# A change to a kernel

A Trainium2 kernel in Tile. Each change is traced through the code before it is run; then its result is given, and at the end why.

## The inputs

From the reference program:

~~~python
kernel_name = 'mk_adaln_d2_jaxref_r8_4f40ed'
~~~

The reference program's inputs, by name, type and shape:

~~~text
L0_attn_x: float32 [16, 512, 128]
L0_attn_w_attn: float32 [128, 384]
L0_attn_w_proj: float32 [128, 128]
L0_ffn_W_r: float32 [128, 128]
L0_ffn_W_k: float32 [128, 128]
L0_ffn_W_v: float32 [128, 128]
L0_ffn_mu_r: float32 [128]
L0_ffn_mu_k: float32 [128]
L0_c: float32 [16, 128]
L0_wmod: float32 [128, 768]
L1_attn_Wq: float32 [128, 128]
L1_attn_Wk: float32 [128, 128]
L1_attn_Wv: float32 [128, 128]
L1_attn_Wg: float32 [128, 128]
L1_attn_Wo: float32 [128, 128]
L1_attn_gn_w: float32 [128]
L1_attn_gn_b: float32 [128]
L1_ffn_Wqkv: float32 [384, 128]
L1_ffn_bqkv: float32 [384]
L1_ffn_Wo: float32 [128, 128]
L1_ffn_bo: float32 [128]
L1_ffn_g1: float32 [128]
L1_ffn_be1: float32 [128]
L1_ffn_g2: float32 [128]
L1_ffn_be2: float32 [128]
L1_ffn_Wg: float32 [8, 128]
L1_ffn_W1: float32 [8, 128, 512]
L1_ffn_b1: float32 [8, 512]
L1_ffn_W2: float32 [8, 512, 128]
L1_ffn_b2: float32 [8, 128]
L1_c: float32 [16, 128]
L1_wmod: float32 [128, 768]
~~~

## The kernel

This version passes the check below. Parts that the changes do not touch are left out, as marked.

~~~python
import math
from contextlib import ExitStack
import numpy as np
import concourse.bass as bass
import concourse.tile as tile
from concourse import mybir
from concourse._compat import with_exitstack
from concourse.masks import make_identity
F32 = mybir.dt.float32
BF16 = mybir.dt.bfloat16
U32, I32 = mybir.dt.uint32, mybir.dt.int32
AF = mybir.ActivationFunctionType
ALU = mybir.AluOpType
AX = mybir.AxisListType
P = 128
B, T, C = 16, 512, 128
NH, HD = 16, 8
MH, MD = 4, 32
NE, DF = 8, 512
NFC = DF // P
NBLK = 16
CH = 32
NCH = T // CH
NG = T // P
NC = P // CH
HV = HD + 1
RG, RH = 4, 4
GRP = 8
DUO = 2 * B
WIDTH = 3
ND = P // DUO
LN_EPS = 1e-5
DEN_EPS = 1e-6
NEG = -1e30
TS = 2 * P
NSLOT = B * T // TS + NE - 1
REGION = B * T
R_X, R_G, R_RES, R_END = np.cumsum([0, C, C, C]).tolist()
E_W1, E_W2, E_NB1, E_OUT, E_END = np.cumsum([0, DF, DF, NFC, 1]).tolist()
NONE = 1e6
# ... lines 41 to 43 left out
NVEC = V_B1 + NE * NFC
NMOD = 7
A_C0, A_WMOD0, A_ATTN, A_PROJ, A_R, A_K, A_V, A_END = np.cumsum(
    [0, B, 6 * C, 3 * C, C, C, C, C]
).tolist()
# ... lines 49 to 54 left out
) = np.cumsum(
    [0, P, RH * HV, 4, CH, NE, P, 2 * T, 2 * T, P, 4 * NBLK, 1, T * B // TS, NE, NE]
).tolist()
def constants():
# ... lines 59 to 61 left out
    c[:, K_BLK : K_BLK + P] = r[:, None] // HD == r[None, :] // HD
    c[:, K_OWN : K_OWN + RH * HV] = r[:, None] % RH == np.arange(RH * HV)[None, :] // HV
    for n in range(2):
        c[:, K_PAIR + n] = r % RH // 2 == n
        c[:, K_PAIR + 2 + n] = r % 2 == n
    c[:, K_CAUSAL : K_CAUSAL + CH] = r[:, None] % CH <= np.arange(CH)[None, :]
    c[:, K_RANK : K_RANK + NE] = NE - np.arange(NE, dtype=f32)
    same = r[:, None] % DUO // B == r[None, :] % DUO // B
    c[:, K_MASK : K_MASK + P] = np.where(same, f32(0.0), f32(NEG))
    inv_freq = f32(1.0) / f32(10000.0) ** (np.arange(0, HD, 2, dtype=f32) / f32(HD))
    freqs = inv_freq[r % (RH * HD) // RH % (HD // 2)][:, None] * np.arange(T, dtype=f32)[None, :]
    head = r // (RH * HD) * RH + r % RH
    gamma = 1.0 - 2.0 ** (-5.0 - head.astype(np.float64))
    decay = gamma[:, None] ** (np.arange(T, dtype=np.float64) - T // 2)[None, :]
    for a, by in enumerate((decay * HD**-0.5, 1.0 / decay)):
        c[:, K_COS + a * T : K_COS + (a + 1) * T] = np.cos(freqs) * by
        c[:, K_SIN + a * T : K_SIN + (a + 1) * T] = np.sin(freqs) * by
# ... lines 79 to 86 left out
def queued(chains, apart, width):
    chains, running, begin, free = iter(chains), [], 0.0, 0.0
    until = dict.fromkeys("PVAG", 0.0)
    while True:
        while len(running) < width and (chain := next(chains, None)) is not None:
            running.append([max(begin, free), chain])
            begin = running[-1][0] + apart
        if not running:
# ... lines 95 to 102 left out
        for stage in took.split(";"):
            ends = []
            for part in stage.split("|"):
                engine, us = part[0], float(part[1:])
                ends.append(max(first[0], until.get(engine, 0.0)) + us)
                if engine in until:
                    until[engine] = ends[-1]
            first[0] = max(ends) + 0.1
def staggered(chains, apart):
    chains, running, step = iter(chains), [], 0
    while True:
        if step % apart == 0 and (chain := next(chains, None)) is not None:
            running.append(chain)
        if not running:
            return
        for chain in list(running):
            if next(chain, chain) is chain:
                running.remove(chain)
        step += 1
@with_exitstack
def tile_adaln(ctx: ExitStack, tc: tile.TileContext, x, wa, wb, vec, wex, const, out):
    nc = tc.nc
    mm = nc.tensor.matmul
    tt, ts = nc.vector.tensor_tensor, nc.vector.tensor_scalar
    stt = nc.vector.scalar_tensor_tensor
    cp = ctx.enter_context(tc.tile_pool(name="const", bufs=1))
    dp = ctx.enter_context(tc.tile_pool(name="dram", bufs=1, space=bass.MemoryType.DRAM))
    token_rows = dp.tile([B * T, R_END], F32, name="token_rows")
    h_rows = dp.tile([B * T, C], F32, name="h_rows")
    mod_rows = dp.tile([B, NMOD * C], F32, name="mod_rows")
    wa_sb = cp.tile([P, A_END], F32, name="wa_sb")
    vec_sb = cp.tile([P, NVEC], F32, name="vec_sb")
    con = cp.tile([P, K_END], F32, name="con")
    wb_sb = cp.tile([P, B_END], F32, name="wb_sb")
    nc.scalar.dma_start(out=wa_sb, in_=wa)
    nc.scalar.dma_start(out=con, in_=const)
    nc.scalar.dma_start(out=vec_sb, in_=vec)
    nc.scalar.dma_start(out=wb_sb, in_=wb)
    blocks = ExitStack()
    wk = blocks.enter_context(tc.tile_pool(name="work", bufs=1))
    rp = blocks.enter_context(tc.tile_pool(name="rec", bufs=1))
    p1 = blocks.enter_context(tc.tile_pool(name="ps1", bufs=2, space=bass.MemoryType.PSUM))
    def bank(b=0):
        return p1.tile([P, T], F32, tag=f"bank{b % WIDTH}", name="bank")
    def own(b, shape, tag, bufs=1):
        return wk.tile(shape, F32, tag=f"{tag}{b % WIDTH}", name=tag, bufs=bufs)
    def of_set(a, shape, tag):
        return wk.tile(shape, F32, tag=f"{tag}_{a}", name=tag, bufs=1)
    def work(tag, b, bufs=1):
        return own(b, [P, T], tag, bufs)
    free_sets, free_scores = [0, 1], [0]
    def taken(free):
        while not free:
            yield "D0.5"
        return free.pop(0)
    def loaded(b):
        t = own(b, [P, NG, C], "x")
        nc.sync.dma_start(out=t, in_=x[b].rearrange("(g p) c -> p g c", p=P))
        return t
    X = {b: loaded(b) for b in range(WIDTH)}
    def wcol(sb, at, n=C):
        return sb[:, at : at + n]
    def v(i):
        return vec_sb[:, i : i + 1]
    def groups(t):
        return t.rearrange("p (g m) -> p g m", m=P)
    ident = cp.tile([P, P], F32, name="ident")
    make_identity(nc, ident)
    blk = wcol(con, K_BLK)
    own_head = wcol(con, K_OWN, RH * HV)
    pair_k, pair_q = (
        [con[:, K_PAIR + 2 * a + n : K_PAIR + 2 * a + n + 1] for n in range(2)] for a in range(2)
    )
    causal = wcol(con, K_CAUSAL, CH)
    mask = wcol(con, K_MASK)
    lneps = cp.tile([P, 1], F32, name="lneps")
    nc.gpsimd.memset(lneps, LN_EPS)
    eps4 = cp.tile([P, NG], F32, name="eps4")
    nc.gpsimd.memset(eps4, LN_EPS)
    power = cp.tile([P, NG], F32, name="power")
    nc.gpsimd.memset(power, -0.5)
    avg = cp.tile([P, P], F32, name="avg")
    nc.gpsimd.memset(avg, 1.0 / C)
    cen = cp.tile([P, P], F32, name="cen")
    tt(cen, ident, avg, ALU.subtract)
    keep = rp.tile([P, RH * HV, NCH], F32, name="keep")
    nc.gpsimd.memset(keep, 1.0)
    nc.gpsimd.memset(keep[:, :, 0:1], 0.0)
    v_pairs, v_chunks, states, values, shifted, v_rows = [], [], [], [], [], []
    for n in range(2):
        t = rp.tile([P, NCH // 2, 2, NH // 2 * HV], F32, name=f"v_pairs{n}")
        nc.gpsimd.memset(t, 0.0)
        v_pairs.append(t)
        t = rp.tile([P, NG, NC, NH * HV], F32, name=f"v_chunks{n}")
        nc.vector.memset(t, 0.0)
        v_chunks.append(t)
        t = rp.tile([P, RG, RH * HV, NCH], F32, name=f"states{n}")
        nc.gpsimd.memset(t, 0.0)
        states.append(t)
        t = rp.tile([P, NG, NH, HV], F32, name=f"values{n}")
        nc.gpsimd.memset(t, 1.0)
        values.append(t)
        v_rows.append(dp.tile([T, NH * HV], F32, name=f"v_rows{n}"))
    for n in range(WIDTH):
        t = rp.tile([P, T + 1], F32, name=f"shifted{n}")
        nc.gpsimd.memset(t[:, 0:1], 0.0)
        shifted.append(t)
    wrot = cp.tile([P, 2, P], F32, name="wrot")
    wqk = wcol(wb_sb, B_Q, 2 * C).rearrange("p (n d) -> p n d", d=RH * HD)
    wrot_v = wrot.rearrange("p a (r d) -> p (a r) d", d=RH * HD)
    half = RH * HD // 2
    ts(wrot_v[:, :, 0:half], wqk[:, :, half:], -1.0, None, ALU.mult)
    nc.vector.tensor_copy(wrot_v[:, :, half:], wqk[:, :, 0:half])
    t_ps = bank()
    nc.tensor.transpose(t_ps[:, 0:C], wcol(wb_sb, B_V), ident)
    wvt = cp.tile([P, C], F32, name="wvt")
    nc.vector.tensor_copy(wvt, t_ps[:, 0:C])
    cen_h = cp.tile([P, P], F32, name="cen_h")
    ts(cen_h, blk, -1.0 / HD, None, ALU.mult)
    tt(cen_h, cen_h, ident, ALU.add)
    wv_ps = bank()
    mm(wv_ps[:, 0:C], lhsT=wvt, rhs=cen_h, start=True, stop=True)
    wv1 = cp.tile([P, C], F32, name="wv1")
    nc.vector.tensor_copy(wv1, wv_ps[:, 0:C])
    mu = vec_sb[:, V_MUR : V_MUK + 1]
    omu = cp.tile([P, 2], F32, name="omu")
    ts(omu, mu, -1.0, 1.0, ALU.mult, ALU.add)
    wmix = cp.tile([P, 2, 2, C], F32, name="wmix")
    for a, at in enumerate((A_R, A_K)):
        ts(wmix[:, a, 0], wcol(wa_sb, at), mu[:, a : a + 1], None, ALU.mult)
        ts(wmix[:, a, 1], wcol(wa_sb, at), omu[:, a : a + 1], None, ALU.mult)
    def modulation(sb, at_c, at_w, name):
        ct = sb[:, at_c : at_c + B]
        sg = cp.tile([P, B], F32, name=name + "_sg")
        nc.scalar.activation(sg, ct, AF.Sigmoid)
        tt(sg, sg, ct, ALU.mult)
        ps = bank()
        for i in range(6):
            mm(
                ps[:, i * B : (i + 1) * B],
                lhsT=sb[:, at_w + i * C : at_w + (i + 1) * C],
                rhs=sg,
                start=True,
                stop=True,
            )
        m = cp.tile([P, 6, B], F32, name=name)
        nc.vector.tensor_copy(m.rearrange("p i b -> p (i b)"), ps[:, : 6 * B])
        for i in (1, 4):
            ts(m[:, i, :], m[:, i, :], 1.0, None, ALU.add)
        for i in (2, 5):
            g = m[:, i, :]
            sign = cp.tile([P, B], F32, name=f"{name}_s{i}")
            ts(sign, g, 0.0, 2.0, ALU.is_ge, ALU.mult)
            ts(sign, sign, -1.0, None, ALU.add)
            size = cp.tile([P, B], F32, name=f"{name}_a{i}")
            stt(size, g, -1.0, g, ALU.mult, ALU.max)
            stt(g, size, 0.25, sign, ALU.max, ALU.mult)
        return m
    mod0 = modulation(wa_sb, A_C0, A_WMOD0, "mod0")
    mod1 = modulation(wb_sb, B_C1, B_WMOD1, "mod1")
    gbe2 = cp.tile([P, B], F32, name="gbe2")
    ts(gbe2, mod1[:, 5, :], v(V_BE2), None, ALU.mult)
    gg2 = cp.tile([P, B], F32, name="gg2")
    ts(gg2, mod1[:, 5, :], v(V_G2), None, ALU.mult)
    mod_sb = cp.tile([B, NMOD, C], F32, name="mod_sb")
    of_entry = (mod0[:, 2], mod0[:, 5], mod1[:, 2], gbe2, gg2, mod1[:, 4], mod1[:, 3])
    for n0 in (0, 4):
        ps = bank()
        some = of_entry[n0 : n0 + 4]
        for n, m in enumerate(some):
            nc.tensor.transpose(ps[0:B, n * C : (n + 1) * C], m, ident)
        nc.vector.tensor_copy(
            mod_sb[:, n0 : n0 + len(some)].rearrange("s n c -> s (n c)"), ps[0:B, 0 : len(some) * C]
        )
    nc.sync.dma_start(out=mod_rows, in_=mod_sb.rearrange("s n c -> s (n c)"))
    wend = cp.tile([P, 3, C], F32, name="wend")
    nc.vector.tensor_copy(wend[:, 0], wcol(wa_sb, A_PROJ))
    ts(wend[:, 1], wcol(wa_sb, A_V), 0.5, None, ALU.mult)
    ts(wend[:, 2], wcol(wb_sb, B_O), 0.5, None, ALU.mult)
    def apart(group, inst):
        tc.declare_no_dep(inst, group=group, reason="rows of different tokens")
        tc.add_to_no_dep_group(group, inst)
    def normed(b, xn):
        st = own(b, [P, NG, 6], "st")
        mv = own(b, [P, NG, 2], "mv")
        for g in range(NG):
            nc.vector.bn_stats(st[:, g, :], X[b][:, g, :])
        for g in range(NG):
            nc.vector.bn_aggr(mv[:, g, :], st[:, g, :])
        yield "V1.9"
        rs = own(b, [P, NG], "rs")
        nc.gpsimd.tensor_tensor(rs, mv[:, :, 1], eps4, ALU.add)
        nc.gpsimd.tensor_tensor(rs, rs, power, ALU.pow)
        yield "G1.3"
        for g in range(NG):
            ts(
                xn[:, g, :],
                X[b][:, g, :],
                mv[:, g, 0:1],
                rs[:, g : g + 1],
                ALU.subtract,
                ALU.mult,
            )
        yield "V1.5"
    def turned(xn, b, m, i, dst):
        ps = bank(b)
        for g in range(NG):
            nc.tensor.transpose(groups(ps)[:, g, :], xn[:, g, :], ident)
        yield "P0.9"
        nc.scalar.activation(
            dst, ps, AF.Identity, bias=m[:, i, b : b + 1], scale=m[:, i + 1, b : b + 1]
        )
        yield "A0.8"
    def norm(b, m, i, dst):
        xn = groups(work("q", b))
        yield from normed(b, xn)
        yield from turned(xn, b, m, i, dst)
    by_time = token_rows.rearrange("(s g p) k -> s p g k", s=B, p=P)
    def gated_weights(b):
        w = own(b, [P, NMOD, C], "gated")
        nc.sync.dma_start(
            out=w.rearrange("p n c -> p (n c)"),
            in_=mod_rows[b : b + 1, :].to_broadcast([P, NMOD * C]),
        )
        return w
    def closing_weights(b, w):
        nc.gpsimd.tensor_tensor(w[:, 0:3], w[:, 0:3], wend, ALU.mult)
        nc.sync.dma_start(
            out=by_time[b, :, :, R_G:R_RES],
            in_=w[:, 4:5].to_broadcast([P, NG, C]),
        )
    def by_token(ps, src, w):
        for g in range(NG):
            mm(
                groups(ps)[:, g, :],
                lhsT=groups(src)[:, g, :],
                rhs=w,
                start=True,
                stop=True,
            )
    def spread_values(b, h, wv):
        a = yield from taken(free_sets)
        vt, vp, vc, vr = values[a], v_pairs[a], v_chunks[a], v_rows[a]
        v_ps = bank(b)
        by_token(v_ps, h, wv)
        yield "P1.0"
        nc.scalar.copy(
            vt.rearrange("p g n k -> p (g n) k")[:, :, 0:HD],
            v_ps.rearrange("p (n d) -> p n d", d=HD),
        )
        rows = vt.rearrange("p g n k -> p g (n k)")
        nc.sync.dma_start(out=vr.rearrange("(g p) k -> p g k", p=P), in_=rows)
        for c in range(NC):
            at = slice(c * CH, (c + 1) * CH)
            nc.sync.dma_start(out=vc[at, :, c], in_=rows[at])
        half = NH // 2 * HV
        by_half = vr.rearrange("(a n s) k -> a s n k", a=2, s=CH)
        for n in range(2):
            for m in range(2):
                at = (2 * n + m) * CH
                nc.sync.dma_start(
                    out=vp[at : at + CH, :, m], in_=by_half[n, :, :, m * half : (m + 1) * half]
                )
        return a
    def masked(a, q, k):
        both = []
        for n, (src, pair) in enumerate(((k, pair_k), (q, pair_q))):
            t = of_set(a, [P, NCH, 2, CH], "kq"[n] + "p")
            for m in range(2):
                nc.scalar.activation(
                    t[:, :, m, :], src.rearrange("p (n s) -> p n s", s=CH), AF.Copy, scale=pair[m]
                )
            both.append(t)
        return both
    def attended(b, own_set, q, k):
        vp, vc = v_pairs[own_set], v_chunks[own_set]
        kp, qp = masked(own_set, q, k)
        kt_ps = bank(b)
        for g in range(NG):
            nc.tensor.transpose(groups(kt_ps)[:, g, :], groups(k)[:, g, :], ident)
        yield "A2.9|P0.7"
        kt = work("h", b)
        nc.vector.tensor_copy(kt, kt_ps)
        yield "V0.7"
        sc = of_set(own_set, [P, RG, 2, NC, 2, CH], "sc")
        added = of_set(own_set, [P, RH * HV, NCH], "added")
        for rr in range(2):
            yield from taken(free_scores)
            s_ps = p1.tile([P, 2, T], F32, tag="scores", name="scores", bufs=1)
            for n in range(2):
                for c in range(NC):
                    for r in range(2):
                        for a in range(2):
                            rows = slice((2 * rr + r) * 32, (2 * rr + r + 1) * 32)
                            ch = (2 * a + n) * NC + c
                            at = (n * NC + c) * 2 * CH
                            mm(
                                s_ps[a * 64 : (a + 1) * 64, r, at : at + 2 * CH],
                                lhsT=kp[rows, ch].rearrange("p m s -> p (m s)"),
                                rhs=qp[rows, ch].rearrange("p m s -> p (m s)"),
                                start=True,
                                stop=True,
                            )
                yield "V0.7|P0.9" if rr and n == 0 else "P0.9"
            tt(
                sc[:, 2 * rr : 2 * rr + 2].rearrange("p r n c m t -> p (r n c m) t"),
                s_ps.rearrange("p r (n t) -> p (r n) t", t=CH),
                causal.unsqueeze(1).to_broadcast([P, 2 * T // CH, CH]),
                ALU.mult,
            )
            free_scores.append(0)
            d_ps = bank(b)
            for g in range(2):
                for r in range(RG):
                    n0 = g * NC * RH * HV
                    mm(
                        d_ps[r * 32 : (r + 1) * 32, n0 : n0 + NC * RH * HV],
                        lhsT=groups(kt)[:, 2 * rr + g, r * 32 : (r + 1) * 32],
                        rhs=vc[:, 2 * rr + g].rearrange("p c (m k) -> p (c m) k", m=2)[
                            :, :, r * 2 * HV : (r + 1) * 2 * HV
                        ],
                        start=True,
                        stop=True,
                    )
                yield "P0.5" if g else "V1.2|P0.5"
            tt(
                added.rearrange("p j c -> p c j")[:, 2 * rr * NC : 2 * (rr + 1) * NC, :],
                d_ps[:, 0 : 2 * NC * RH * HV].rearrange("p (c j) -> p c j", j=RH * HV),
                own_head.unsqueeze(1).to_broadcast([P, 2 * NC, RH * HV]),
                ALU.mult,
            )
        inc = of_set(own_set, [P, RH * HV, NCH], "inc")
        nc.vector.tensor_tensor_scan(
            inc.rearrange("p j n -> p (j n)"),
            keep.rearrange("p j n -> p (j n)"),
            added.rearrange("p j n -> p (j n)"),
            0.0,
            ALU.mult,
            ALU.add,
        )
        state = states[own_set]
        for r in range(RG):
            rows = slice(r * 32, (r + 1) * 32)
            copy = nc.gpsimd.tensor_copy if r % 2 else nc.scalar.copy
            copy(state[rows, r], inc[rows])
        o_ps = [bank(b), bank(b)]
        for n in range(2):
            for r in range(RG):
                for m in range(2):
                    for c in range(NC):
                        for a in range(2):
                            k0 = (r * 2 + m) * HV
                            mm(
                                o_ps[a][c * CH : (c + 1) * CH, 0 : 2 * NH * HV].rearrange(
                                    "p (n r x m k) -> p n r m x k", n=2, r=RG, x=2, m=2
                                )[:, n, r, m],
                                lhsT=sc[a * 64 : (a + 1) * 64, r, n, c, m],
                                rhs=vp[a * 64 : (a + 1) * 64, n * NC + c, :, k0 : k0 + HV],
                                start=n == 0 and r == 0 and m == 0,
                                stop=False,
                                skip_group_check=True,
                            )
                yield "P0.5" if n or r else "V2.2|A1.5|G1.6|P0.5"
        for n in range(2):
            for c in range(NC):
                for a in range(2):
                    ch = (2 * a + n) * NC + c
                    if ch:
                        mm(
                            o_ps[a][c * CH : (c + 1) * CH, n * NH * HV : (n + 1) * NH * HV],
                            lhsT=q[:, ch * CH : (ch + 1) * CH],
                            rhs=state[:, :, :, ch - 1].rearrange("p r j -> p (r j)"),
                            start=False,
                            stop=n == 1,
                            skip_group_check=True,
                        )
            yield "P1.5"
        free_sets.append(own_set)
        return [o[:, 0 : 2 * NH * HV].rearrange("p (n k) -> p n k", k=HV) for o in o_ps]
    def closed(b, y, w, finish):
        y_ps = bank(b)
        for g in range(NG):
            nc.tensor.transpose(groups(y_ps)[:, g, :], groups(y)[:, g, :], ident)
        yield "P0.7"
        yt = work("h", b)
        yield from finish(yt, y_ps)
        pr = bank(b)
        by_token(pr, yt, w)
        yield "P1.1"
        xb = X[b].rearrange("p g c -> p (g c)")
        tt(xb, xb, pr, ALU.add)
        yield "V0.8"
    def linear_attention(b):
        if b >= WIDTH:
            X[b] = loaded(b)
        w = gated_weights(b)
        yield "D3.0"
        h = work("h", b)
        yield from norm(b, mod0, 0, h)
        own_set = yield from spread_values(b, h, wcol(wa_sb, A_ATTN + 2 * C))
        qk_ps = [bank(b), bank(b)]
        for a in range(2):
            mm(qk_ps[a], lhsT=wcol(wa_sb, A_ATTN + a * C), rhs=h, start=True, stop=True)
        yield "A0.6|P1.9"
        qk = []
        for a in range(2):
            ex = work("ex", b)
            nc.scalar.activation(ex, qk_ps[a], AF.Relu, scale=-1.0)
            nc.scalar.activation(ex, ex, AF.Exp, scale=-1.0)
            t = work("qk"[a], b)
            stt(t, qk_ps[a], 0.0, ex, ALU.max, ALU.add)
            qk.append(t)
            yield "A1.3;V0.8"
        closing_weights(b, w)
        halves = yield from attended(b, own_set, *qk)
        y = work("ex", b)
        for a, o in enumerate(halves):
            rd = own(b, [P, 2 * NH], "rd", bufs=2)
            ts(rd, o[:, :, HD], DEN_EPS, None, ALU.add)
            nc.vector.reciprocal(rd, rd)
            tt(
                y[:, a * 2 * C : (a + 1) * 2 * C].rearrange("p (n d) -> p n d", d=HD),
                o[:, :, 0:HD],
                rd.unsqueeze(2).to_broadcast([P, 2 * NH, HD]),
                ALU.mult,
            )
            yield "V1.0"
        def finish(yt, y_ps):
            nc.scalar.copy(yt, y_ps)
            yield "A0.6"
        yield from closed(b, y, w[:, 0], finish)
        return w
    def channel_mix(b, w):
        hs = shifted[b % WIDTH]
        yield from norm(b, mod0, 3, hs[:, 1 : T + 1])
        r_ps = bank(b)
        for g in range(NG):
            for late in range(2):
                mm(
                    groups(r_ps)[:, g, :],
                    lhsT=hs[:, 1 - late + g * P : 1 - late + (g + 1) * P],
                    rhs=wmix[:, 0, late],
                    start=late == 0,
                    stop=late == 1,
                )
        yield "P2.0"
        k_ps = bank(b)
        for late in range(2):
            mm(
                k_ps,
                lhsT=wmix[:, 1, late],
                rhs=hs[:, 1 - late : 1 - late + T],
                start=late == 0,
                stop=late == 1,
            )
        yield "P1.9"
        th = work("th", b)
        nc.scalar.activation(th, r_ps, AF.Tanh, scale=0.5)
        ka = work("h", b)
        nc.scalar.activation(ka, k_ps, AF.Relu)
        nc.scalar.activation(ka, ka, AF.Square)
        yield "A1.9"
        vp = bank(b)
        by_token(vp, ka, w[:, 1])
        yield "P1.1"
        stt(th, th, 1.0, vp, ALU.add, ALU.mult)
        yield "V0.8"
        xb = X[b].rearrange("p g c -> p (g c)")
        nc.gpsimd.tensor_tensor(xb, xb, th, ALU.add)
        yield "G1.3"
    def retention(b, w):
        h = work("h", b)
        yield from norm(b, mod1, 0, h)
        own_set = yield from spread_values(b, h, wv1)
        qk = []
        for a in range(2):
            ps = bank(b)
            mm(ps, lhsT=wcol(wb_sb, B_Q + a * C), rhs=h, start=True, stop=True)
            rot_ps = bank(b)
            mm(rot_ps, lhsT=wrot[:, a, :], rhs=h, start=True, stop=True)
            yield "G1.1|P1.9"
            t, rot = work("qk"[a], b), work("ex", b)
            tt(t, ps, wcol(con, K_COS + a * T, T), ALU.mult)
            tt(rot, rot_ps, wcol(con, K_SIN + a * T, T), ALU.mult)
            yield "V1.4"
            nc.gpsimd.tensor_tensor(t, t, rot, ALU.add)
            qk.append(t)
        g_ps = bank(b)
        mm(g_ps, lhsT=wcol(wb_sb, B_G), rhs=h, start=True, stop=True)
        yield "G1.1|P1.0"
        gate = work("th", b)
        nc.scalar.activation(gate, g_ps, AF.Tanh, scale=0.5)
        yield "A0.7"
        stt(gate, gate, 1.0, g_ps, ALU.add, ALU.mult)
        yield "V0.8"
        halves = yield from attended(b, own_set, *qk)
        y = work("ex", b)
        for a, o in enumerate(halves):
            yv = y[:, a * 2 * C : (a + 1) * 2 * C].rearrange("p (n d) -> p n d", d=HD)
            rd = own(b, [P, 2 * NH], "rd", bufs=2)
            nc.scalar.activation(yv, o[:, :, 0:HD], AF.Square)
            nc.vector.tensor_reduce(rd, yv, AX.X, ALU.add)
            nc.scalar.activation(rd, rd, AF.Sqrt, bias=lneps, scale=1.0 / HD)
            nc.vector.reciprocal(rd, rd)
            tt(yv, o[:, :, 0:HD], rd.unsqueeze(2).to_broadcast([P, 2 * NH, HD]), ALU.mult)
            yield "A0.4;V0.4;A0.3;V0.6"
        def finish(yt, y_ps):
            nc.scalar.activation(yt, y_ps, AF.Identity, bias=v(V_GNB), scale=v(V_GNW))
            yield "A0.8"
            tt(yt, yt, gate, ALU.mult)
            yield "V0.7"
        yield from closed(b, y, w[:, 2], finish)
    def both_layers(b):
        w = yield from linear_attention(b)
        yield from channel_mix(b, w)
        yield from retention(b, w)
        res, xn = work("ex", b), groups(work("q", b))
        nc.gpsimd.tensor_tensor(
            groups(res), X[b], w[:, 3].unsqueeze(1).to_broadcast([P, NG, C]), ALU.add
        )
        nc.sync.dma_start(out=by_time[b, :, :, R_RES:R_END], in_=groups(res))
        yield from normed(b, xn)
        for n, op in ((5, ALU.mult), (6, ALU.add)):
            nc.gpsimd.tensor_tensor(xn, xn, w[:, n : n + 1].to_broadcast([P, NG, C]), op)
        nc.sync.dma_start(out=h_rows.rearrange("(s g p) c -> s p g c", s=B, p=P)[b], in_=xn)
    queued((both_layers(b) for b in range(B)), 40.0, WIDTH)
    blocks.close()
    psum = ExitStack()
    wk = psum.enter_context(tc.tile_pool(name="work2", bufs=2))
    p1 = psum.enter_context(tc.tile_pool(name="ps1b", bufs=7, space=bass.MemoryType.PSUM))
    def bank(b=0):
        return p1.tile([P, T], F32, tag="bank", name="bank")
    def work(tag, bufs=2):
        return wk.tile([P, T], F32, tag=tag, name=tag, bufs=bufs)
    def work2(tag, bufs=2):
        return wk.tile([P, 2, T], F32, tag=tag, name=tag, bufs=bufs)
    ep = ctx.enter_context(tc.tile_pool(name="experts", bufs=1, side="right"))
    order = dp.tile([NE * REGION, 1], F32, name="order")
    none = ep.tile([P, NE * REGION // P], F32, name="none")
# ... lines 642 to 645 left out
    ex = ep.tile([P, NE, E_END], F32, name="ex")
    nc.sync.dma_start(out=ex[:, :, 0 : E_NB1], in_=wex)
    nc.vector.tensor_scalar(
        ex[:, :, E_NB1 : E_OUT],
        vec_sb[:, V_B1 : V_B1 + NE * NFC].rearrange("p (e f) -> p e f", f=NFC),
        -1.0,
# ... lines 652 to 655 left out
    for e in range(NE):
        for f in range(NFC):
            mm(
                eo[:, e : e + 1],
                lhsT=ex[:, e, E_W2 + f * C : E_W2 + (f + 1) * C],
                rhs=v(V_B1 + e * NFC + f),
                start=f == 0,
                stop=f == NFC - 1,
            )
    nc.vector.tensor_tensor(
        ex[:, :, E_OUT], eo[:, 0:NE], vec_sb[:, V_B2 : V_B2 + NE], ALU.add
    )
    wg = ep.tile([P, NE], F32, name="wg")
    nc.vector.tensor_scalar(wg, wcol(wb_sb, B_GATE, NE), v(V_G1), None, ALU.mult)
    wg_ps = bank()
    mm(wg_ps[:, 0:NE], lhsT=cen, rhs=wg, start=True, stop=True)
    mm(
        wg_ps[:, NE : 2 * NE],
        lhsT=v(V_BE1).to_broadcast([P, P]),
        rhs=wcol(wb_sb, B_GATE, NE),
        start=True,
        stop=True,
    )
    wgc = ep.tile([P, 2, NE], F32, name="wgc")
    nc.vector.tensor_copy(wgc.rearrange("p a e -> p (a e)"), wg_ps[:, 0 : 2 * NE])
    tri = ep.tile([P, P], BF16, name="tri")
    nc.vector.tensor_copy(tri, wcol(con, K_TRI))
    ones = ep.tile([P, P], BF16, name="ones")
    nc.gpsimd.memset(ones, 1.0)
    cnt = ep.tile([P, NE, 5], F32, name="cnt")
    nc.vector.tensor_copy(cnt[:, :, 0], wcol(con, K_REG, NE))
    keep5 = ep.tile([P, NE, 5], F32, name="keep5")
    nc.gpsimd.memset(keep5, 1.0)
    nc.gpsimd.memset(keep5[:, :, 0:1], 0.0)
    few_ps = p1.tile([P, 2, 2, P], F32, tag="few", name="few_ps", bufs=1)
    k_own, att_own = [], []
    for n in range(2):
        t = wk.tile([P, 4 * ND, MH, DUO], F32, name=f"k_own{n}", bufs=1)
        nc.gpsimd.memset(t, 0.0)
        k_own.append(t)
        t = wk.tile([P, 4 * MH, ND, DUO], F32, name=f"att_own{n}", bufs=1)
        nc.vector.memset(t, 0.0)
        att_own.append(t)
    def duos(t):
        return t.rearrange("p (n m) -> p n m", m=DUO)
    def attention(i, h):
        rows = work("rows")
        for g in range(4):
            nc.sync.dma_start(out=groups(rows)[:, g, :], in_=h_group[:, :, 4 * i + g, :])
        yield "D3.0"
        h_ps = bank()
        for g in range(4):
            nc.tensor.transpose(groups(h_ps)[:, g, :], groups(rows)[:, g, :], ident)
        yield "P0.7"
        nc.scalar.copy(h, h_ps)
        yield "A0.6"
        qk_ps = [bank(), bank()]
        for a in range(2):
            mm(qk_ps[a], lhsT=wcol(wb_sb, B_QKV + a * C), rhs=h, start=True, stop=True)
        yield "P1.9"
        q = work("q")
        nc.scalar.activation(q, qk_ps[0], AF.Identity, bias=v(V_BQ))
        ko, ao = k_own[i % 2], att_own[i % 2]
        for n in range(MH):
            rows = slice(n * MD, (n + 1) * MD)
            src = duos(qk_ps[1])[rows]
            if n % 2:
                ts(ko[rows, :, n], src, vec_sb[rows, V_BK : V_BK + 1], None, ALU.add)
            else:
                nc.scalar.activation(
                    ko[rows, :, n], src, AF.Identity, bias=vec_sb[rows, V_BK : V_BK + 1]
                )
        v_ps = bank()
        for g in range(4):
            mm(
                v_ps[:, g * P : (g + 1) * P],
                lhsT=h[:, g * P : (g + 1) * P],
                rhs=wcol(wb_sb, B_QKV + 2 * C),
                start=True,
                stop=True,
            )
        yield "P1.1|A2.1|V1.5"
        vt = work("vt")
        nc.scalar.copy(vt, v_ps)
        s_ps = bank()
        for g in range(4):
            for d in range(ND):
                t0 = g * P + d * DUO
                mm(
                    s_ps[d * DUO : (d + 1) * DUO, g * P : (g + 1) * P],
                    lhsT=q[:, t0 : t0 + DUO],
# ... lines 747 to 749 left out
                )
        yield "A0.6|P1.9"
        sc = work("sc")
        stt(
            groups(sc),
            groups(s_ps),
            1.0 / math.sqrt(MD),
            mask.unsqueeze(1).to_broadcast([P, 4, P]),
# ... lines 758 to 760 left out
        top = wk.tile([P, MH * 4], F32, tag="top", name="top")
        nc.vector.tensor_reduce(top, duos(sc), AX.X, ALU.max)
        yield "V1.4"
        nc.gpsimd.tensor_tensor(
            duos(sc), duos(sc), top.unsqueeze(2).to_broadcast([P, MH * 4, DUO]), ALU.subtract
        )
        yield "G1.1"
        nc.scalar.activation(sc, sc, AF.Exp)
        yield "A0.7"
        tot = wk.tile([P, MH * 4], F32, tag="tot", name="tot")
        nc.vector.tensor_reduce(tot, duos(sc), AX.X, ALU.add)
        nc.vector.reciprocal(tot, tot)
        yield "V1.0"
        nc.gpsimd.tensor_tensor(
            duos(sc), duos(sc), tot.unsqueeze(2).to_broadcast([P, MH * 4, DUO]), ALU.mult
        )
        yield "G1.1"
        att = work("att")
        nc.vector.transpose(att, sc)
        yield "V0.7"
        for d in range(ND):
            rows = slice(d * DUO, (d + 1) * DUO)
            nc.scalar.copy(ao[rows, :, d], duos(att)[rows])
        yield "A2.6"
        ot_ps = bank()
        for g in range(4):
            for n in range(MH):
                v0 = g * P + n * MD
                mm(
                    ot_ps[n * MD : (n + 1) * MD, g * P : (g + 1) * P],
                    lhsT=vt[:, v0 : v0 + MD],
# ... lines 792 to 794 left out
                )
        yield "P1.7"
        o = work("o")
        nc.scalar.activation(o, ot_ps, AF.Identity, bias=v(V_BV))
        yield "A0.7"
        pr_ps = bank()
        mm(pr_ps, lhsT=wcol(wb_sb, B_O2), rhs=o, start=True, stop=True)
        yield "P1.0"
        stt(h, pr_ps, v(V_BO), h, ALU.add, ALU.add)
        yield "V0.8"
    def small(shape, tag, dtype=F32):
        return wk.tile(shape, dtype, tag=tag, name=tag)
    def stats(pool, src, n, tag):
        st = pool.tile([P, n, 6], F32, tag=tag + "_st", name="st", bufs=3)
        mv = pool.tile([P, n, 2], F32, tag=tag + "_mv", name="mv", bufs=3)
# ... lines 810 to 814 left out
        rs = pool.tile([P, n], F32, tag=tag + "_rs", name="rs", bufs=3)
# ... lines 816 to 819 left out
    def route(i, r):
# ... lines 821 to 824 left out
        for g in range(4):
            mm(
                lg[:, g * NE : (g + 1) * NE],
                lhsT=r[:, g * P : (g + 1) * P],
# ... lines 829 to 831 left out
            )
        yield "P1.6"
        st = small([P, 4, 6], "r_st")
        mv = small([P, 4, 2], "r_mv")
# ... lines 836 to 842 left out
        nc.gpsimd.tensor_tensor(rs, rs, power, ALU.pow)
        yield "G1.3"
        off = small([P, 4], "r_off")
        stt(off, mv[:, :, 0], -1.0, rs, ALU.mult, ALU.mult)
        yield "V0.2"
        row = work("row")
        for g in range(4):
            nc.scalar.activation(
# ... lines 851 to 870 left out
        nc.vector.tensor_reduce(top, eq, AX.X, ALU.max)
        yield "A1.6|V0.6"
        nc.vector.tensor_tensor(
            eq, eq, top.unsqueeze(2).to_broadcast([P, 4, NE]), ALU.is_equal
        )
        nc.vector.tensor_tensor(
            eq, eq, wcol(con, K_RANK, NE).unsqueeze(1).to_broadcast([P, 4, NE]), ALU.mult
        )
        first = small([P, 4], "first")
        nc.vector.tensor_reduce(first, eq, AX.X, ALU.max)
        yield "V0.6"
        nc.vector.tensor_tensor(
            eq, eq, first.unsqueeze(2).to_broadcast([P, 4, NE]), ALU.is_equal
        )
        hot = small([P, 4, NE], "hot", BF16)
        nc.vector.tensor_copy(hot, eq)
        yield "V0.5"
        pos_ps = few_ps[:, i % 2, 1]
        hot_f = hot.rearrange("p g e -> p (g e)")
        mm(pos_ps[:, 0 : 4 * NE], lhsT=tri, rhs=hot_f, start=True, stop=True)
        mm(pos_ps[:, 4 * NE : 8 * NE], lhsT=ones, rhs=hot_f, start=True, stop=True)
        yield "P0.3"
        nc.vector.tensor_copy(
            cnt[:, :, 1:5], pos_ps[:, 4 * NE : 8 * NE].rearrange("p (g e) -> p e g", e=NE)
# ... lines 895 to 904 left out
        nc.vector.tensor_copy(cnt[:, :, 0], cum[:, :, 4])
        yield "V0.9"
        pos = small([P, 4, NE], "pos")
        nc.vector.tensor_tensor(
# ... lines 909 to 916 left out
        idx = wk.tile([P, 4], U32, tag="idx", name="idx", bufs=8)
        nc.vector.tensor_copy(idx, to)
        yield "V0.7"
        for g in range(4):
            put = nc.gpsimd.indirect_dma_start(
# ... lines 922 to 926 left out
            apart("order", put.ins)
            yield "G1.2"
    def attend_and_route(i):
        h = work("hb", 6)
        yield from attention(i, h)
        yield from route(i, h)
    queued((attend_and_route(i) for i in range(NBLK)), 11.0, 6)
    psum.close()
    tp = ctx.enter_context(tc.tile_pool(name="tiles", bufs=1))
    sp = ctx.enter_context(tc.tile_pool(name="ps", bufs=2, space=bass.MemoryType.PSUM))
    def table(shape, name, dtype=F32):
        return tp.tile(shape, dtype, name=name)
    count = table([P, NE], "count")
    tt(count, cnt[:, :, 0], wcol(con, K_REG, NE), ALU.subtract)
    nfill = T * B // TS
    fill = table([P, NE, nfill], "fill")
    tt(
        fill,
        count.unsqueeze(2).to_broadcast([P, NE, nfill]),
        wcol(con, K_FILL, nfill).unsqueeze(1).to_broadcast([P, NE, nfill]),
        ALU.is_gt,
    )
    tiles = table([P, NE], "tiles")
# ... lines 950 to 954 left out
    start = table([P, NE], "start")
    tt(start, upto, tiles, ALU.subtract)
    slot_n = con[:, K_ROW : K_ROW + 1]
    ind = table([P, NE], "ind")
    ts(ind, start, slot_n, None, ALU.is_le)
    tmp = table([P, NE], "tmp")
    ts(tmp, upto, slot_n, None, ALU.is_gt)
# ... lines 962 to 985 left out
    turn_ps = sp.tile([P, 2, 2, TS], F32, tag="turn", name="turn_ps", bufs=1)
    out_ps = sp.tile([P, 2, TS], F32, tag="out", name="out_ps", bufs=1)
# ... lines 988 to 1001 left out
    def expert_tile(s):
        x_in = tp.tile([P, 2, R_END], F32, tag="x_in", name="x_in", bufs=6)
# ... lines 1004 to 1012 left out
        w = tp.tile([P, E_END], F32, tag="w", name="w", bufs=4)
# ... lines 1014 to 1019 left out
        y = tp.tile([P, TS], F32, tag="y", name="y", bufs=4)
        nc.scalar.activation(y, x_ps, AF.Identity, bias=v(V_BE1), scale=v(V_G1))
        yield
        h_ps = sp.tile([P, NFC, TS], F32, tag="h_ps", name="h_ps")
# ... lines 1024 to 1032 left out
        hid = tp.tile([P, NFC, TS], F32, tag="hid", name="hid", bufs=3)
        tt(hid, h_ps, w[:, E_NB1:E_OUT].unsqueeze(2).to_broadcast([P, NFC, TS]), ALU.max)
        yield
        o_ps = out_ps[:, s % 2]
# ... lines 1037 to 1045 left out
        acc = tp.tile([P, TS], F32, tag="acc", name="acc", bufs=3)
# ... lines 1047 to 1053 left out
        off = tp.tile([P, 2], F32, tag="off", name="off", bufs=3)
        stt(off, mv[:, :, 0], -1.0, rs, ALU.mult, ALU.mult)
        yield
        z = tp.tile([P, 2, C], F32, tag="z", name="z", bufs=4)
# ... lines 1058 to 1080 left out
def kernel(**inputs):
# ... lines 1082 to 1084 left out
    def packed(*columns):
        return np.ascontiguousarray(np.concatenate(columns, axis=1))
# ... lines 1087 to 1149 left out
    args = [
        nc.dram_tensor(
# ... lines 1152 to 1155 left out
    args.append(nc.dram_tensor("out_x", (B, T, C), F32, kind="ExternalOutput").ap())
# ... lines 1157 to 1163 left out
~~~

## The check

Each version is built for the chip and then run in the instruction-level simulator with its race detector on. The run must end, and the outputs must be finite and agree with the reference within bounds. A version can fail by a data race, a semaphore race, a deadlock, NaN or inf, wrong values, a read of memory that it has not written, or a refusal by the build. The simulator fills memory that was never written with NaN and refuses most reads of bytes that still belong to an earlier tile. Tile gives a tile its slot at its first write; tiles of one tag take their slots in the order in which the code first writes them, while other ready work may be reordered; a deadlock over slots is found when the kernel is built. The race detector takes semaphore waits and drains, with what follows from them, as order. Queue order serves between TensorE's matmuls and transposes, except in the row-tile case below; on another engine it does not order a compute instruction's write after an earlier compute instruction's read, whatever the distance. It also counts as data races, when nothing orders them, two engines on one PSUM bank and 32-partition quadrant, reads included; two matmuls from different row tiles of one tiling mode into one bank and quadrant; and two Pool instructions in which different Q7 cores both read or both write the same 16 partitions, the cores being counted from each operand's start partition. A wait on an engine's compute instruction covers its earlier compute instructions. Most reads of SBUF or PSUM bytes last written under another tensor's name are refused, padding included.

## Change 1, to the kernel above

~~~diff
--- before.py
+++ after.py
@@ -188,7 +188,7 @@
     keep = rp.tile([P, RH * HV, NCH], F32, name="keep")
     nc.gpsimd.memset(keep, 1.0)
     nc.gpsimd.memset(keep[:, :, 0:1], 0.0)
-    v_pairs, v_chunks, states, values, shifted, v_rows = [], [], [], [], [], []
+    v_pairs, v_chunks, values, shifted, v_rows = [], [], [], [], []
     for n in range(2):
         t = rp.tile([P, NCH // 2, 2, NH // 2 * HV], F32, name=f"v_pairs{n}")
         nc.gpsimd.memset(t, 0.0)
@@ -196,9 +196,6 @@
         t = rp.tile([P, NG, NC, NH * HV], F32, name=f"v_chunks{n}")
         nc.vector.memset(t, 0.0)
         v_chunks.append(t)
-        t = rp.tile([P, RG, RH * HV, NCH], F32, name=f"states{n}")
-        nc.gpsimd.memset(t, 0.0)
-        states.append(t)
         t = rp.tile([P, NG, NH, HV], F32, name=f"values{n}")
         nc.gpsimd.memset(t, 1.0)
         values.append(t)
@@ -440,43 +437,40 @@
             ALU.mult,
             ALU.add,
         )
-        state = states[own_set]
-        for r in range(RG):
-            rows = slice(r * 32, (r + 1) * 32)
-            copy = nc.gpsimd.tensor_copy if r % 2 else nc.scalar.copy
-            copy(state[rows, r], inc[rows])
         o_ps = [bank(b), bank(b)]
         for n in range(2):
             for r in range(RG):
                 for m in range(2):
+                    for c, a in [(c, (c + d) % 2) for d in range(2) for c in range(NC)]:
+                        k0 = (r * 2 + m) * HV
+                        mm(
+                            o_ps[a][c * CH : (c + 1) * CH, 0 : 2 * NH * HV].rearrange(
+                                "p (n r x m k) -> p n r m x k", n=2, r=RG, x=2, m=2
+                            )[:, n, r, m],
+                            lhsT=sc[a * 64 : (a + 1) * 64, r, n, c, m],
+                            rhs=vp[a * 64 : (a + 1) * 64, n * NC + c, :, k0 : k0 + HV],
+                            start=n == 0 and r == 0 and m == 0,
+                            stop=False,
+                            skip_group_check=True,
+                        )
+                yield "P0.5" if n or r else "V2.2|P0.5"
+        for r in range(RG):
+            rows = slice(r * 32, (r + 1) * 32)
+            for a in range(2):
+                for n in range(2):
                     for c in range(NC):
-                        for a in range(2):
-                            k0 = (r * 2 + m) * HV
+                        ch = (2 * a + n) * NC + c
+                        k0 = (n * RG + r) * RH * HV
+                        if ch:
                             mm(
-                                o_ps[a][c * CH : (c + 1) * CH, 0 : 2 * NH * HV].rearrange(
-                                    "p (n r x m k) -> p n r m x k", n=2, r=RG, x=2, m=2
-                                )[:, n, r, m],
-                                lhsT=sc[a * 64 : (a + 1) * 64, r, n, c, m],
-                                rhs=vp[a * 64 : (a + 1) * 64, n * NC + c, :, k0 : k0 + HV],
-                                start=n == 0 and r == 0 and m == 0,
-                                stop=False,
+                                o_ps[a][c * CH : (c + 1) * CH, k0 : k0 + RH * HV],
+                                lhsT=q[rows, ch * CH : (ch + 1) * CH],
+                                rhs=inc[rows, :, ch - 1],
+                                start=False,
+                                stop=n == 1 and r == RG - 1,
                                 skip_group_check=True,
                             )
-                yield "P0.5" if n or r else "V2.2|A1.5|G1.6|P0.5"
-        for n in range(2):
-            for c in range(NC):
-                for a in range(2):
-                    ch = (2 * a + n) * NC + c
-                    if ch:
-                        mm(
-                            o_ps[a][c * CH : (c + 1) * CH, n * NH * HV : (n + 1) * NH * HV],
-                            lhsT=q[:, ch * CH : (ch + 1) * CH],
-                            rhs=state[:, :, :, ch - 1].rearrange("p r j -> p (r j)"),
-                            start=False,
-                            stop=n == 1,
-                            skip_group_check=True,
-                        )
-            yield "P1.5"
+            yield "P0.6"
         free_sets.append(own_set)
         return [o[:, 0 : 2 * NH * HV].rearrange("p (n k) -> p n k", k=HV) for o in o_ps]
     def closed(b, y, w, finish):
~~~

### Trace

1. The diff, hunk by hunk.
- Hunk 1 drops the list `states`.
- Hunk 2 drops `states0`, `states1` (pool `rec`, [128, 4, 36, 16] fp32) and their Pool memsets.
- Hunk 3a drops the four copies `copy(state[rows, r], inc[rows])` on ScalarE and Pool.
- Hunk 3b reorders the (c, a) loop of the score-times-value matmuls into `o_ps[0]`, `o_ps[1]` (tag `bank{b % 3}`, bufs 2).
- Hunk 3c replaces the K=128 state matmuls by K=32 matmuls per `r`, reading `q[rows]` and `inc[rows]`, writing 36 columns at `k0`.
- The yield strings change.

2. Removed names. The printed `attended` no longer uses `states` or `state`. SBUF shrinks by 2 × 4·36·16·4 = 18,432 bytes a partition. The left-out parts are not judged; the block-phase functions are printed whole.

3. Hunk 3b, order and flags. The list gives d=0: (0,0), (1,1), (2,0), (3,1); d=1: (0,1), (1,0), (2,1), (3,0). All eight (c, a) pairs appear once. Does the new order break `start=n == 0 and r == 0 and m == 0`? Each pair writes bank a, partitions 32c..32c+31, so its own bank × quadrant. The Trainium skill, "PSUM — Partial Sum Buffer", states that a first matmul clears the written-bits over the bank only on the quadrants it writes. So the eight starts do not clear each other. Later (n, r, m) write disjoint columns n·144 + r·36 + x·18 + m·9 and overwrite where bits are clear. All 288 columns get written once.

4. Hunk 3b, row tiles. `lhsT=sc[a * 64 : (a + 1) * 64, ...]` is K=64, M=32. Row tile a always writes `o_ps[a]`: rows 0..63 go to one bank, rows 64..127 to the other. No bank receives two row tiles of this mode, in any order.

5. Hunk 3c, values. Old: `rhs=state[:, :, :, ch - 1]` as [128, 144], with block r non-zero only on rows 32r..32r+31, output columns n·144 + r·36 + j. New: `k0 = (n * RG + r) * RH * HV` = n·144 + r·36, contraction over rows 32r..32r+31 of `q` and `inc`. For n=1, r=2: k0 = 216, columns 216..251; last, n=1, r=3: 252..287, inside the 288 read back. The dropped terms were products with zeros, so the sums are the same. `ch = (2 * a + n) * NC + c` is unchanged, 0..15, with ch=0 skipped; `ch - 1` runs 0..14. Step 3 left the bits set on all 288 columns, so `start=False` accumulates. Arithmetic closes.

6. Hunk 3c, operands. `lhsT=q[rows, ch * CH : (ch + 1) * CH]` is [32, 32], `rhs=inc[rows, :, ch - 1]` is [32, 36] with step 16, both fp32 SBUF, both starting at partition 32r (0, 32, 64, 96). The output starts at partition 32c. These are 32×32 tiles at position (32r, 32c), on the starts that the Trainium skill, "TensorE: Matmul & The Clock Gate", lists as allowed. The score matmuls already take K=32 slices `kp[rows, ch]` at the same four starts. No printed line gives the build a reason to refuse.

7. The moved read of `inc`. It is written whole by `nc.vector.tensor_tensor_scan(inc.rearrange("p j n -> p (j n)"), ...)` under tag `inc_{own_set}` before any read. Tile puts a wait from TensorE on the scan. `inc` now lives until the last state matmul. The tag has bufs 1 per set, and `free_sets.append(own_set)` comes after the last matmul is traced, so the next owner's scan is traced later and waits for the release. `q` was read here before as well. No slot cycle and no unwritten read.

8. Hunk 3c, the TensorE stream by hand.
- r=0 (row tile 0): a=0, n=0: c=1,2,3 into bank A, columns 0..35; n=1: c=0..3 into bank A, columns 144..179; then a=1: eight matmuls into bank B, quadrants 0..3 twice. 15 matmuls.
- r=1 (row tile 32): the same banks and quadrants, columns 36..71 and 180..215.
- r=2 (row tile 64): columns 72..107 and 216..251.
- r=3 (row tile 96): columns 108..143 and 252..287.

So bank A, quadrant 1 is written by row tile 0 (r=0, a=0, n=0, c=1) and then by row tile 32 (r=1, a=0, n=0, c=1), both in 32×32 mode. The same holds for all eight bank × quadrant pairs and all four row tiles. The bank depends on `a`, not on `r`.

9. Is that pair ordered? The check says queue order serves between TensorE instructions except across row tiles, and counts two matmuls from different row tiles of one tiling mode into one bank and quadrant as a race. The Trainium skill, "PSUM — Partial Sum Buffer", says different row tiles cannot use one bank at the same time and that software must synchronise them; disjoint columns do not help. The eight bank B matmuls between the two are distance on the queue, not a wait. Tile gives two TensorE instructions into one bank queue order only, which leaves this case to the author. The score matmuls show the intended form: `s_ps[a * 64 : (a + 1) * 64, r, ...]` gives each row tile of a round its own bank, and rounds are parted by the VectorE read of `s_ps`.

10. Could another wait cover the pair? Order would need a chain from r=0's matmuls through a semaphore to r=1's. The r=1 matmuls depend on the scan and on `q`, both already met at r=0; the scan precedes r=0, so it carries nothing about r=0's completion. The removed copies gave TensorE waits on ScalarE and Pool, which ordered reads of `state` only. `yield "P0.6"` merely lets `queued` trace another chain's stage. Such a stage could put a TensorE wait between two `r` trips, but that wait helps only if it follows, directly or through other engines' waits, from the completion of a TensorE instruction at or after r=0's matmuls. That takes a matmul, an evacuation and a dependent matmul inside each gap. Chains start 40.0 apart, so entry 0 reaches `attended` in `linear_attention` with few neighbours, and the last entry's `retention` ends alone. There are 32 calls with three gaps each; all 96 being covered is not credible. The suspicion stands.

11. Remaining neighbours. The step from the 64-row matmuls to the 32-row matmuls into one bank crosses tiling modes, which the rule as stated does not count. Readers of `o_ps` (`ts(rd, o[:, :, HD], ...)`, the Square) wait on the last matmul into the tile, which covers earlier ones. `stop=n == 1 and r == RG - 1` marks the last write per quadrant and alters no data.

12. Weighing. Shapes, flags, values, lifetimes and space close. The one open fault is steps 8 to 10: row tiles 0, 32, 64, 96 write the same bank and quadrant of `o_ps[a]` with only queue order between them. A build refusal would come earlier, but no printed line supports one. The forecast is a data race, a PSUM bank conflict between the r=0 and r=1 state matmuls, most likely in the first `attended` call of entry 0.

Verdict before the run: it fails with a data race (chance of passing: 10 in 100).

### Result

The version failed with a data race.

~~~text
PsumBankConflict: PSUM bank conflict (core 0): PE WRITE(bank_381) and the earlier PE WRITE(bank_381) both use PSUM bank 1, partitions 32-63, and nothing orders them: the earlier instruction is PE instruction #271 and engine PE is only synchronized with PE instructions through #134. PSUM collision: two Tensor Engine matmuls from different row tiles (stationary operands at SBUF partitions 0 and 32, tiling mode 32x32) write the same PSUM bank quadrant (partitions 32-63 and 32-63) without ordering. The PE array runs different row tiles of one tiling mode concurrently; on trn2 this is NRT error 1004 (PSUM_COLLISION) at 4 or more fp32 columns per matmul and silently wrong sums at 1-2 columns.
Prior Instruction I-515 :  PE Matmult out=[dt.float32@bank_381_set+16528:[[512, 32], [1, 36]]] in=[dt.float32@inc_379_set+4:[[576, 32], [16, 36]], dt.float32@q_267_set+160:[[512, 32], [1, 32]]] start_tensor_calc=False stop_tensor_calc=False tile_size=(32, 32) tile_position=(0, 32) 
Current Instruction I-526 :  PE Matmult out=[dt.float32@bank_381_set+16420:[[512, 32], [1, 36]]] in=[dt.float32@inc_379_set+18432:[[576, 32], [16, 36]], dt.float32@q_267_set+16416:[[512, 32], [1, 32]]] start_tensor_calc=False stop_tensor_calc=False tile_size=(32, 32) tile_position=(32, 32) 
~~~

## Trying a fix

Steps 8 to 10 found it: I-515 (row tile 0, column 132 of `q`) and I-526 (row tile 32, column 96) write bank_381, partitions 32-63, columns 36 apart, while PE is synchronized only through #134. Each bank needs a semaphore round trip between successive `r`.

~~~diff
--- before.py
+++ after.py
@@ -439,4 +439,5 @@
         )
         o_ps = [bank(b), bank(b)]
+        seen = own(b, [P, RG - 1, 2, 2 * RG], "seen")
         for n in range(2):
             for r in range(RG):
@@ -471,4 +472,11 @@
                                 skip_group_check=True,
                             )
+                if r < RG - 1:
+                    nc.vector.tensor_copy(
+                        seen[:, r, a],
+                        o_ps[a][:, 0 : 2 * NH * HV].rearrange("p (k j) -> p k j", j=RH * HV)[
+                            :, :, 0
+                        ],
+                    )
             yield "P0.6"
         free_sets.append(own_set)
~~~

Each VectorE copy reads one column of all eight 36-column blocks on 128 partitions, so it waits for the current row tile and the next row tile's matmuls into that bank wait for it. Six copies per call add 192 bytes per chain tag, against 18,432 freed, and no PSUM. The remaining risk is the read of a partial sum before `stop`; the written columns and bits stay unchanged, so passing is likely. Chance of passing: 85 in 100.

The patched version passed the check.

The pass confirms the wait and the read before `stop`; the version was not run on a chip. "column 132" should be 160, "column 96" should be 32, and "columns 36 apart" should be 108: the outputs start at columns 144 and 36. The patch cures the fault. Six VectorE copies per call fill `seen`, which nothing reads; they serve only to order the row tiles of one bank.

## Why change 1 failed

The Trainium skill, "PSUM — Partial Sum Buffer", gives the deciding rule: different row tiles must not use one bank at the same time, and software must synchronise them. Before the change, `lhsT=q[:, ch * CH : (ch + 1) * CH]` was a K=128 operand, one row tile, where queue order serves.

On a chip, 36 columns exceeds the 4 at which overlapping writes raise error 1004. Whether these writes overlap in time was not run.

The trace in hindsight. Steps 8 and 9 decided it, and they hold. Step 8 named the right later matmul and quadrant; the message pairs it with the last r=0 writer of that quadrant (n=1, c=1), where step 8 took the first (n=0, c=1).

The first run settles step 6, since the build accepted the 32×32 operands, and step 10 for this gap, since no wait covered it. It supports step 11, since the change of tiling mode was not reported before this pair; the pass of the patched version, which keeps that change of mode, supports it further. The timing argument in step 10 rested on the partly left-out `queued`. That the call is entry 0's first is likely, not named.

To carry over. When a K=128 matmul over zero-padded blocks is split into K=32 slices, list bank × quadrant against row tile for every loop trip. Two row tiles of one tiling mode that share a bank and quadrant need a wait or an explicit drain between them, even at disjoint columns.
